# A change to a kernel

A Trainium2 kernel in raw Bass for eight cores. Each change is traced through the code before it is run; then its result is given, and at the end why.

## The inputs

From the reference program:

~~~python
kernel_name = 'mk_seq_postln_d1_jaxref_2048_7a1d29'
def setup_inputs(seed: int = 0):
    np.random.seed(seed)
    _w = jnp.asarray
    def _L0_attn_setup():
        import jax, jax.numpy as jnp
        import numpy as np
        B, T, D = (4, 2048, 2048)
        HS, NH, NG = (128, 16, 4)
        R = NH // NG
        key = jax.random.key(seed)
        ks = jax.random.split(key, 8)
        s = 0.02
        return {'x': jax.random.normal(ks[0], (B, T, D), dtype=jnp.float32), 'WQ': jax.random.normal(ks[1], (HS * NH, D), dtype=jnp.float32) * s, 'bQ': jax.random.normal(ks[2], (HS * NH,), dtype=jnp.float32) * s, 'WK': jax.random.normal(ks[3], (HS * NG, D), dtype=jnp.float32) * s, 'bK': jax.random.normal(ks[4], (HS * NG,), dtype=jnp.float32) * s, 'WV': jax.random.normal(ks[5], (HS * NG, D), dtype=jnp.float32) * s, 'bV': jax.random.normal(ks[6], (HS * NG,), dtype=jnp.float32) * s, 'proj': jax.random.normal(ks[7], (HS * NH, D), dtype=jnp.float32) * s}
    _L0_attn_in = _L0_attn_setup()
    def _L0_ffn_setup():
        import jax, jax.numpy as jnp
        import numpy as np
        B, S, H, I = (1, 64, 2048, 6144)
        def _quantized_matmul(x, w, scale):
            wq = w.astype(jnp.float8_e4m3fn).astype(x.dtype)
            y = jnp.einsum('bsi,io->bso', x, wq)
            return y * scale
        key = jax.random.key(seed)
        ks = jax.random.split(key, 7)
        return {'x': jax.random.normal(ks[0], (B, S, H), dtype=jnp.float32), 'gate_w': jax.random.normal(ks[1], (H, I), dtype=jnp.float32) * 0.02, 'up_w': jax.random.normal(ks[2], (H, I), dtype=jnp.float32) * 0.02, 'down_w': jax.random.normal(ks[3], (I, H), dtype=jnp.float32) * 0.02, 'gate_scale': jax.random.uniform(ks[4], (I,), dtype=jnp.float32, minval=0.5, maxval=1.5), 'up_scale': jax.random.uniform(ks[5], (I,), dtype=jnp.float32, minval=0.5, maxval=1.5), 'down_scale': jax.random.uniform(ks[6], (H,), dtype=jnp.float32, minval=0.5, maxval=1.5)}
    _L0_ffn_in = _L0_ffn_setup()
    _d = {
        "L0_attn_x": _L0_attn_in["x"],
        "L0_attn_WQ": _L0_attn_in["WQ"],
        "L0_attn_bQ": _L0_attn_in["bQ"],
        "L0_attn_WK": _L0_attn_in["WK"],
        "L0_attn_bK": _L0_attn_in["bK"],
        "L0_attn_WV": _L0_attn_in["WV"],
        "L0_attn_bV": _L0_attn_in["bV"],
        "L0_attn_proj": _L0_attn_in["proj"],
        "L0_ffn_gate_w": _L0_ffn_in["gate_w"],
        "L0_ffn_up_w": _L0_ffn_in["up_w"],
        "L0_ffn_down_w": _L0_ffn_in["down_w"],
        "L0_ffn_gate_scale": _L0_ffn_in["gate_scale"],
        "L0_ffn_up_scale": _L0_ffn_in["up_scale"],
        "L0_ffn_down_scale": _L0_ffn_in["down_scale"],
    }
    _x0 = _d["L0_attn_x"]
    _d["L0_attn_x"] = jax.random.normal(jax.random.fold_in(jax.random.key(seed), 1), (4, 2048, 2048), dtype=_x0.dtype)
    del _x0
    return _d
~~~

## The kernel

This version passes the check below. Parts that the changes do not touch are left out, as marked.

~~~python
import contextlib
import itertools
import numpy as np
import ml_dtypes
import concourse.bass as bass
import concourse.mybir as mybir
from concourse.bass_utils import run_bass_kernel_spmd
from concourse.alu_op_type import AluOpType
AF = mybir.ActivationFunctionType
AX = mybir.AxisListType
F32 = mybir.dt.float32
BF16 = mybir.dt.bfloat16
I32 = mybir.dt.int32
ADD, SUB, MUL, MAXOP = AluOpType.add, AluOpType.subtract, AluOpType.mult, AluOpType.max
BAND, BOR = AluOpType.bitwise_and, AluOpType.bitwise_or
INV_SQRT_HS = 0.08838834764831845
B, T, D, I = 4, 2048, 2048, 6144
DC, IC, NQ, NTOK = D // 128, I // 128, 8, 1024
NCORES = 2 * B
CHUNKS = [[0, 3, 4, 7, 8, 11, 12, 15], [1, 2, 5, 6, 9, 10, 13, 14]]
EXT = [256 * (q + 1) for q in range(NQ)]
EXPBITS, HALFBIT = 0x7F800000, 0x00400000
SHIFT = float(2 ** 20)
MAGIC_MIN = 1.5 * 2.0 ** 14
PIECES = [(k, i, p) for i in range(2) for k in "gu" for p in range(2)]
NP_EARLY = len(PIECES)
STEP_P = []
# ... lines 28 to 34 left out
NPC = len(PIECES)
assert NPC == 288
ND_AT = [sum(1 for x in PIECES[:j + 1] if x[0] == "d") for j in range(NPC)]
PIECE = {x: j for j, x in enumerate(PIECES)}
NF0 = 42
SPILL = {x: j for j, x in enumerate((i, h) for i in range(IC) for h in range(2) if h or i >= NF0)}
NX = 96
KV_FIRST = {0: 0, 1: 16, 2: 64, 3: 80}
Q_FIRST = {0: 32, 1: 48}
SQN, XFN, WRN = 6, 4, 4
def phase_of(n):
    for sc, f in KV_FIRST.items():
        if f <= n < f + DC:
            return ("kv", sc, n - f)
    for h, f in Q_FIRST.items():
        if f <= n < f + DC:
            return ("q", h, n - f)
PHASES = [(0, "kv", 0, 0), (16, "kv", 1, 8), (32, "q", 0, 16), (48, "q", 1, 20), (64, "kv", 2, 24), (80, "kv", 3, 32)]
EVICT_AFTER = {f + DC - 1 + 5: (f, kind, k, e0) for f, kind, k, e0 in PHASES if f + DC - 1 + 5 < NX}
EVICT_END = PHASES[-1]
WQ_AT = {12 + (5 * w) // 4: w for w in range(DC)}
RND_A1 = {41: 1, 44: 1, 47: 1, 50: 1, 55: 1, 58: 1, 61: 1, 64: 1}
assert sum(RND_A1.values()) == NP_EARLY
NG = [(EXT[q] + 511) // 512 for q in range(NQ)]
GW = [[min(512, EXT[q] - 512 * g) for g in range(NG[q])] for q in range(NQ)]
G0 = [sum(NG[:q]) for q in range(NQ + 1)]
SCOL = [0, 512, 1024] + [0] * (NQ - 3)
GROUPS = [(q, g) for q in range(NQ) for g in range(NG[q])]
PROJ_AT = [0, 0, 2, 2, 0, 0, 0, 0]
SCORE_AT = [3, 4, 5, 6, 7, None, None, None]
def last_group(n):
    q, g = GROUPS[n]
    return g == NG[q] - 1
def gu_at(i, h):
    return 1 + (i + 2 * h if i < 2 else 2 * i + h)
def build_program():
    nc = bass.Bass("TRN2", target_bir_lowering=False)
    dram = lambda n, s, d, k="ExternalInput": nc.dram_tensor(n, s, d, kind=k).ap()
    x_seq_t = dram("x_seq_t", [D, T], F32)
    x_own_t = dram("x_own_t", [D, NTOK], F32)
    x_own = dram("x_own", [NQ, 128, D], F32)
    wqt = dram("wqt", [D, D], F32)
    wkt = dram("wkt", [D, 512], F32)
# ... lines 78 to 89 left out
    eyeb = dram("eyeb", [128, 128], BF16)
    y = dram("y", [NQ, 128, D], F32, k="ExternalOutput")
    sc_d = dram("sc_d", [48, 128, 2048], BF16, k="Internal")
    sc_x1 = dram("sc_x1", [NQ, 128, D], F32, k="Internal")
    sc_f = dram("sc_f", [2, IC, 128, 1024], BF16, k="Internal")
    es = contextlib.ExitStack()
    BASE = 16512
    def at(n, kb, s, d):
        return nc.alloc_sbuf_tensor_at(n, s, d, offset=BASE + int(kb * 1024))
    def sem(n):
        return es.enter_context(nc.semaphore(n))
    BVI = at("BVI", 0, [128, 512], F32)
    QW = [at(f"QW{p}", 2 + 4 * p, [128, 1024], F32) for p in range(4)]
    QM = [at(f"QM{p}", 18 + 4 * p, [128, 1024], F32) for p in range(2)]
    WG = [at(f"WG{p}", 26 + 8 * p, [128, 2048], BF16) for p in range(2)]
    WU = [at(f"WU{p}", 30 + 8 * p, [128, 2048], BF16) for p in range(2)]
    KH = [at(f"KH{s}", 42 + 16 * s, [128, 2048], BF16) for s in range(4)]
    KL = [at(f"KL{s}", 46 + 16 * s, [128, 2048], BF16) for s in range(4)]
    VH = [at(f"VH{s}", 50 + 16 * s, [128, 2048], BF16) for s in range(4)]
    VL = [at(f"VL{s}", 54 + 16 * s, [128, 2048], BF16) for s in range(4)]
    WKR = [at(f"WKR{i}", 58 + 4 * i, [128, 512], F32) for i in range(WRN)]
    WVR = [at(f"WVR{i}", 60 + 4 * i, [128, 512], F32) for i in range(WRN)]
    WQH = at("WQH", 74, [128, DC * 512], BF16)
    WQL = at("WQL", 90, [128, DC * 512], BF16)
    WQX = [at("WQXa", 106, [128, 2048], F32), at("WQXb", 2, [128, 2048], F32)]
    WQT = at("WQT", 114, [128, 1024], F32)
    WQR = [at(f"WQR{i}", 118 + 2 * i, [128, 512], F32) for i in range(2)]
    QZ = at("QZ", 106, [128, 8 * 2 * 4 * 128], BF16)
    WKH = at("WKH", 122, [128, DC * 512], BF16)
    WKL = at("WKL", 138, [128, DC * 512], BF16)
    WVH = at("WVH", 154, [128, DC * 512], BF16)
    WVL = at("WVL", 170, [128, DC * 512], BF16)
    SQH = [at(f"SQH{i}", 186 + 2 * i, [128, 512], BF16) for i in range(SQN)]
    SQL = [at(f"SQL{i}", 187 + 2 * i, [128, 512], BF16) for i in range(SQN)]
    XF = [at(f"XF{i}", 198 + 2 * i, [128, 512], F32) for i in range(XFN)]
    PSH = at("PSH", 122, [128, 4 * D], BF16)
    PSL = at("PSL", 138, [128, 4 * D], BF16)
# ... lines 127 to 130 left out
    ZHL = at("ZHL", 180, [128, 1024], BF16)
    ZH, ZL = ZHL[:, 0:512], ZHL[:, 512:1024]
    PT = [at(f"PT{i}", 182 + 2 * i, [128, 1024], BF16) for i in range(3)]
    MSK = [at(f"MSK{i}", 188 + i, [128, 512], BF16) for i in range(2)]
    PRJ = [at(f"PRJ{i}", (2, 10, 18, 198)[i], [128, D], F32) for i in range(4)]
    R = [at(f"R{i}", 154 + 8 * i, [128, D], F32) for i in range(2)]
    XNH = [at(f"XNH{i}", 170 + 8 * i, [128, D], BF16) for i in range(2)]
    XNL = [at(f"XNL{i}", 174 + 8 * i, [128, D], BF16) for i in range(2)]
    XO = [at(f"XO{i}", (2, 10, 18, 198, 190, 82, 90, 98)[i], [128, D], F32) for i in range(NQ)]
    XT = [at(f"XT{i}", 42 + 32 * i, [128, 4, 2, DC, 128], BF16) for i in range(2)]
    ZERO = nc.alloc_sbuf_tensor_at("ZERO", [128, 512], BF16, offset=BASE + 196 * 1024)
    GS = [at(f"GS{i}", 190 + 2 * i, [128, 512], F32) for i in range(2)]
    FF = [at(f"FF{i}", 194 + 2 * i, [128, 512], F32) for i in range(2)]
    FO = [at(f"FO{i}", 198 + 2 * i, [128, 1024], BF16) for i in range(2)]
    DO = [at(f"DO{i}", 202 + 2 * i, [128, 1024], BF16) for i in range(2)]
    F0 = [at(f"F0_{i}", 106 + 2 * i, [128, 1024], BF16) for i in range(NF0)]
    WD = [at(f"WD{i}", 2 + 4 * i, [128, 2048], BF16) for i in range(6)]
    DSC = at("DSC", 26, [128, D], F32)
    Y = [at(f"Y{i}", 42 + 8 * i, [128, D], F32) for i in range(4)]
    F0T = at("F0T", 106 + 2 * NF0, [128, 1024 * (IC - NF0)], BF16)
    F1 = [at(f"F1_{g}", (74 if g < 4 else 106) + 8 * g, [128, 4096], BF16) for g in range(12)]
    WDL = WD[0:2] + [at(f"WDL{i}", 106 + 4 * i, [128, 2048], BF16) for i in range(8)] + \
        [at(f"WDL{i}", 34 + 4 * (i - 8), [128, 2048], BF16) for i in range(8, 10)]
    TD = [at(f"TD{i}", 202 + 2 * i, [128, 512], F32) for i in range(2)]
    small = [BASE + 206 * 1024]
    def sm(n, cols, d=F32):
        t = nc.alloc_sbuf_tensor_at(n, [128, cols], d, offset=small[0])
        small[0] += -(-cols * (2 if d == BF16 else 4) // 32) * 32
        assert small[0] <= 229344
        return t
    IDB = sm("IDB", 128, BF16)
    GSC, USC = sm("GSC", IC), sm("USC", IC)
    BQR, BQ8, BQS, BK = sm("BQR", 16), sm("BQ8", 8), sm("BQS", 4), sm("BK", 4)
    NEGM = [sm(f"NEGM{i}", 1) for i in range(2)]
    RS = [sm(f"RS{i}", 4) for i in range(2)]
    RSUM = sm("RSUM", 1)
    RR = [sm(f"RR{i}", 1) for i in range(4)]
    STATS = sm("STATS", 96)
    MV, VE, SD, R0, T1, RSTD, NMR = [sm(n, 8) for n in ("MV", "VE", "SD", "R0", "T1", "RSTD", "NMR")]
    with contextlib.ExitStack() as st:
        PSA = st.enter_context(nc.psum_tensor("PSA", [128, 2048], F32))
        PSB = st.enter_context(nc.psum_tensor("PSB", [128, 2048], F32))
    with contextlib.ExitStack() as st:
        st.enter_context(nc.psum_tensor("PSA_again", [128, 2048], F32))
        TB = [st.enter_context(nc.psum_tensor(f"TB{i}", [128, 1024], BF16)) for i in range(4)]
# ... lines 176 to 193 left out
    s_psh, s_psl = sem("proj_hi"), sem("proj_lo")
    s_xo = [sem(f"xo_in{p}") for p in range(NQ)]
    s_pm, s_ra, s_var, s_sd, s_rstd = sem("out_matmul"), sem("out_added"), sem("var_ready"), sem("std_ready"), sem("rstd_ready")
    s_nh, s_n1, s_nl = sem("xn_hi"), sem("xn_done"), sem("xn_lo")
    s_th = [sem(f"xn_hi_turned{p}") for p in range(2)]
    s_tl = [sem(f"xn_lo_turned{p}") for p in range(2)]
    s_x1o = [sem(f"x1_out{p}") for p in range(2)]
    s_fo = [sem(f"f_out{p}") for p in range(2)]
# ... lines 202 to 210 left out
    def bank_done(e, f, kind, k, b):
        nb = 8 if kind == "kv" else 4
        if b == nb - 1:
            e.wait_ge(s_xd, f + DC)
        else:
            before = sum((7 if p[1] == "kv" else 3) for p in PHASES if p[0] < f)
            e.wait_ge(s_bk7, before + b + 1)
    def qz(q, hl, gg):
        o = ((q * 2 + hl) * 4 + gg) * 128
        return QZ[:, o:o + 128]
    def q_half(h, hl, oc):
        v = QZ[:].rearrange("p (q l g c) -> p q l g c", q=8, l=2, g=4)
        return v[:, 4 * h:4 * h + 4, hl, oc, :]
    def sy(e):
# ... lines 225 to 234 left out
            if n >= XFN:
                e.wait_ge(s_xl, n - XFN + 1)
            src = x_seq_t if kind == "kv" else x_own_t
            e.dma_start(out=XF[n % XFN][:], in_=src[d * 128:(d + 1) * 128, k * 512:(k + 1) * 512]
                        ).then_inc(s_xf[n % XFN], 16)
        e.wait_ge(s_xd, NX - 4)
        for i in range(2):
            e.dma_start(out=MSK[i][:], in_=masks[i]).then_inc(s_msk, 16)
        for q in range(NQ):
            z_turn(e, q)
            if q == 1:
                xo_load(e, 0, s_psl, 1)
                xo_load(e, 1, s_psl, 2)
            if q == 2:
                xo_load(e, 2, s_psl, 3)
                xo_load(e, 3, s_psl, 4)
            if q == 6:
                xo_load(e, 4, s_t, len(GROUPS))
                for t in range(5, NQ):
                    xo_load(e, t, s_pv, len(GROUPS))
        for t in range(NQ):
            e.wait_ge(s_nh, t + 1)
            e.dma_start(out=XT[t // 4][:, t % 4, 0], in_=XNH[t % 2][:], transpose=True).then_inc(s_th[t % 2], 16)
            e.wait_ge(s_n1, t + 1)
            if t < 7:
                e.dma_start(out=sc_x1[t], in_=R[t % 2][:]).then_inc(s_x1o[t % 2], 16)
            e.wait_ge(s_nl, t + 1)
            e.dma_start(out=XT[t // 4][:, t % 4, 1], in_=XNL[t % 2][:], transpose=True).then_inc(s_tl[t % 2], 16)
        e.dma_start(out=sc_x1[7], in_=R[1][:]).then_inc(s_x1o[1], 16)
        for (i, h), m in SPILL.items():
            e.wait_ge(s_fl, 2 * i + h + 1)
            e.dma_start(out=sc_f[h, i], in_=FO[m % 2][:]).then_inc(s_fo[m % 2], 16)
            if i == 46 and h == 1:
                e.wait_ge(s_qd, NPC)
                e.wait_ge(s_st[0], 16 * 48)
                e.wait_ge(s_st[1], 16 * 48)
                for dk in range(6):
                    e.dma_start(out=WD[dk][:], in_=sc_d[dk]).then_inc(s_wd[dk], 16)
                e.wait_ge(s_um, 2 * 47)
                e.dma_start(out=DSC[:], in_=dscb).then_inc(s_ds, 16)
        for m in range(2):
            e.wait_ge(s_fo[m], 16 * (len(SPILL) // 2))
        e.dma_start(out=F0T[:].rearrange("p (i c) -> p i c", c=1024),
                    in_=sc_f[0, NF0:IC].rearrange("i p c -> p i c")).then_inc(s_f0, 16)
        for dk in range(6, 86):
            h, c, g = dk // 48, dk // 12 % 4, dk % 12
            e.wait_ge(s_dt, dk - 5)
            e.dma_start(out=WD[dk % 6][:], in_=sc_d[dk % 48]).then_inc(s_wd[dk % 6], 16)
            if c == 0 and g == 6:
                if h:
                    e.wait_ge(s_yo, 64)
                for t in range(4):
                    e.dma_start(out=Y[t][:], in_=sc_x1[4 * h + t]).then_inc(s_yl, 16)
            if dk in (14, 18, 22, 26):
                f1_load(e, (dk - 14) // 4)
            if 36 + 4 + 6 <= dk < 54:
                f1_load(e, dk - 42)
            if dk == 53:
                y_out(e, 0)
            if dk >= 64 and dk < 74:
                e.dma_start(out=WDL[dk - 62][:], in_=sc_d[dk - 26]).then_inc(s_wl3, 16)
        y_out(e, 1)
        e.wait_ge(s_yo, 16 * 11)
    def z_turn(e, q):
        e.wait_ge(s_zl, q + 1)
        e.dma_start(out=QZ[:, q * 1024:(q + 1) * 1024].rearrange("p (j c) -> p j c", c=128), in_=ZHL[:],
                    transpose=True).then_inc(s_zd, 16)
    def xo_load(e, t, free, n):
        e.wait_ge(free, n)
        e.dma_start(out=XO[t][:], in_=x_own[t]).then_inc(s_xo[t], 16)
    def f1_load(e, g):
        e.dma_start(out=F1[g][:].rearrange("p (i c) -> p i c", c=1024),
                    in_=sc_f[1, 4 * g:4 * g + 4].rearrange("i p c -> p i c")).then_inc(s_f1[g], 16)
    def y_out(e, h):
        for t in range(4):
            if h and t == 3:
                for c in (2, 3):
                    sl = slice(c * 512, (c + 1) * 512)
                    e.wait_ge(s_yv, c - 1)
                    e.dma_start(out=y[7][:, sl], in_=Y[3][:, sl]).then_inc(s_yo, 16)
            else:
                e.wait_ge(s_yn, 4 * h + t + 1)
                e.dma_start(out=y[4 * h + t], in_=Y[t][:]).then_inc(s_yo, 16)
    def gp(e):
        e.dma_start(out=WVR[0][:], in_=wvt[0:128, :]).then_inc(s_wv0, 16)
        for w in range(DC):
            if w < 2:
                e.wait_ge(s_xl, 9 + w)
            else:
                e.wait_ge(s_wqa, w - 1)
            e.dma_start(out=WQX[w % 2][:], in_=wqt[w * 128:(w + 1) * 128, :]).then_inc(s_wq[w % 2], 16)
        def load(j):
            k, i, p = PIECES[j]
            src = {"g": wgate, "u": wup, "d": wdown}[k]
            e.dma_start(out=QW[j % 4][:], in_=src[i][:, p * 1024:(p + 1) * 1024]).then_inc(s_qw[j % 4], 16)
        e.wait_ge(s_wqa, DC)
        for j in range(4):
            load(j)
        for j in range(NP_EARLY):
            e.wait_ge(s_qd, j + 1)
            if j + 4 < NP_EARLY:
                load(j + 4)
        for group in ((0, 1, 2), (3,)):
            for r, gg in itertools.product(range(4), group):
                src = proj[(gg + 4 * r) * 128:(gg + 4 * r + 1) * 128, :]
                if r == 0:
                    if gg == 3:
                        e.wait_ge(s_xl, NX)
                    e.dma_start(out=PRJ[gg][:], in_=src).then_inc(s_pj[gg], 16)
                else:
                    e.wait_ge(s_pj[gg], 16 * r)
                    e.dma_start(out=PRJ[gg][:], in_=src, accum_op=ADD).then_inc(s_pj[gg], 16)
        e.wait_ge(s_ra, 12)
        for j in range(NP_EARLY, NP_EARLY + 4):
            load(j)
        for j in range(NP_EARLY, NPC):
            k, i, p = PIECES[j]
            e.wait_ge(s_qd, j + 1)
            if k == "d":
                m = ND_AT[j] - 1
                e.dma_start(out=sc_d[i][:, p * 1024:(p + 1) * 1024], in_=DO[m % 2][:]).then_inc(s_st[m % 2], 16)
            if j + 4 < NPC:
                load(j + 4)
    def ac(e):
        nv = [0]
        def shift(n, last):
            for j in range(nv[0], min(nv[0] + n, last)):
                e.wait_ge(s_qw[j % 4], 16 * (j // 4 + 1))
                if j >= 2:
                    e.wait_ge(s_qd, j - 1)
                e.activation(QM[j % 2][:], QW[j % 4][:], AF.Copy, bias=0.0, scale=SHIFT).then_inc(s_qv, 1)
            nv[0] = min(nv[0] + n, last)
        e.dma_start(out=XF[0][:], in_=x_seq_t[0:128, 0:512]).then_inc(s_xf[0], 16)
        e.wait_ge(s_zero, 1)
        e.activation(SD[:, 0:1], R0[:, 0:1], AF.Copy)
        def evict_hi(f, kind, k, e0):
            if kind == "kv":
                for b in range(8):
                    bank_done(e, f, kind, k, b)
                    if b < 4:
                        e.activation(KH[k][:, b * 512:(b + 1) * 512], bank[b], AF.Identity,
                                     bias=BK[:, b:b + 1], scale=1.0).then_inc(s_eh, 1)
                    else:
                        e.activation(VH[k][:, (b - 4) * 512:(b - 3) * 512], bank[b], AF.Copy).then_inc(s_eh, 1)
            else:
                if k == 0:
                    e.wait_ge(s_bqs, 1)
                for oc in range(4):
                    bank_done(e, f, kind, k, oc)
                    e.activation(q_half(k, 0, oc), bank[4 * k + oc].rearrange("p (a b) -> p a b", b=128),
                                 AF.Identity, bias=BQS[:, oc:oc + 1], scale=1.0).then_inc(s_eh, 1)
        for n in range(NX):
            if n < DC and n:
                e.wait_ge(s_wr[n % WRN], 32 * (n // WRN + 1) - (16 if n % WRN == 0 else 0))
                e.activation(WKH[:, n * 512:(n + 1) * 512], WKR[n % WRN][:], AF.Copy)
                e.activation(WVH[:, n * 512:(n + 1) * 512], WVR[n % WRN][:], AF.Copy).then_inc(s_wh, 1)
            e.wait_ge(s_xf[n % XFN], 16 * (n // XFN + 1))
            if n >= SQN:
                e.wait_ge(s_xd, n - SQN + 1)
            if n == 5:
                e.wait_ge(s_warm, 1)
            e.activation(SQH[n % SQN][:], XF[n % XFN][:], AF.Copy).then_inc(s_xh, 1)
            if n == 0:
                e.wait_ge(s_wv0, 16)
                e.activation(WVH[:, 0:512], WVR[0][:], AF.Copy).then_inc(s_wh, 1)
            if n == 3:
                for dst, src in ((BQR, bq), (BK, bk), (IDB, eyeb), (GSC, gsc), (USC, usc), (BVI, bvb)):
                    e.dma_start(out=dst[:], in_=src).then_inc(s_const, 16)
            if n - 1 in WQ_AT:
                w = WQ_AT[n - 1]
                e.wait_ge(s_wqr, w + 1)
                e.activation(WQH[:, w * 512:(w + 1) * 512], WQR[w % 2][:], AF.Copy).then_inc(s_wqh, 1)
            if n in EVICT_AFTER:
                e.wait_ge(s_const, 96)
                evict_hi(*EVICT_AFTER[n])
            if n == 38:
                shift(1, NP_EARLY)
            if n in RND_A1:
                shift(1, NP_EARLY)
        evict_hi(*EVICT_END)
        def expo(q, g):
            if g == 0:
                e.wait_ge(s_mx, q + 1)
                if q >= 2:
                    e.wait_ge(s_ph, G0[q - 1])
                    e.wait_ge(s_rr, q - 1)
            w = GW[q][g]
            o = SCOL[q] + g * 512
            e.activation(P32[q % 2][:, g * 512:g * 512 + w], PSA[:, o:o + w], AF.Exp, bias=NEGM[q % 2][:],
                         scale=1.0, accum_out=RS[q % 2][:, g:g + 1]).then_inc(s_ex, 1)
        def pt_copy(q, g):
            n, w = G0[q] + g, GW[q][g]
            e.wait_ge(s_t, n + 1)
            if n >= 3:
                e.wait_ge(s_pv, n - 2)
            e.activation(PT[n % 3][:, 0:2 * w], TB[n % 2][:, 0:2 * w], AF.Copy).then_inc(s_ev, 1)
        expo(0, 0)
        expo(1, 0)
        pt_copy(0, 0)
        expo(2, 0)
        expo(2, 1)
        pt_copy(1, 0)
        for q in range(NQ):
            x = SCORE_AT[q]
            for g in range(NG[q]):
                n = G0[q] + g
                if n + 2 < len(GROUPS):
                    pt_copy(*GROUPS[n + 2])
                if g == 0:
                    for gg in range(sum(PROJ_AT[:q]), sum(PROJ_AT[:q + 1])):
                        e.wait_ge(s_pj[gg], 64)
                        e.activation(PSH[:, gg * D:(gg + 1) * D], PRJ[gg][:], AF.Copy).then_inc(s_psh, 1)
                if x:
                    for k in range(NG[x]) if last_group(n) else ():
                        if k >= min(g, NG[x]):
                            expo(x, k)
                    if not last_group(n) and g < NG[x]:
                        expo(x, g)
            e.wait_ge(s_z, q + 1)
# ... lines 454 to 456 left out
        def norm(t):
            rs, nm = RSTD[:, t % 2:t % 2 + 1], NMR[:, t % 2:t % 2 + 1]
            e.wait_ge(s_rstd, t + 1)
            if t == 1:
                e.wait_ge(s_zd, 16 * NQ)
            if t >= 2:
                e.wait_ge(s_th[t % 2], 16 * (t // 2))
            e.activation(XNH[t % 2][:], R[t % 2][:], AF.Identity, bias=nm, scale=rs).then_inc(s_nh, 1)
            e.activation(R[t % 2][:], R[t % 2][:], AF.Identity, bias=nm, scale=rs).then_inc(s_n1, 1)
        for t in range(NQ):
            e.wait_ge(s_var, t + 1)
            e.activation(SD[:, t % 2:t % 2 + 1], VE[:, t % 2:t % 2 + 1], AF.Sqrt).then_inc(s_sd, 1)
            norm(t)
        def silu(k):
            i, h = k // 2, k % 2
            e.wait_ge(s_gm, gu_at(i, h))
            if k >= 2:
                e.wait_ge(s_f, k - 1)
            e.activation(GS[h][:], bank[4 * (i % 2) + h], AF.Silu, scale=GSC[:, i:i + 1]).then_inc(s_gs, 1)
        def f_hi(k):
            i, h = k // 2, k % 2
            e.wait_ge(s_f, k + 1)
            m = SPILL.get((i, h))
            if m is not None and m >= 2:
                e.wait_ge(s_fo[m % 2], 16 * (m // 2))
            if k == 48:
                e.wait_ge(s_x1o[0], 64)
                e.wait_ge(s_x1o[1], 64)
            e.activation(f_slot(i, h)[:, 0:512], FF[h][:], AF.Copy).then_inc(s_fh, 1)
# ... lines 486 to 510 left out
    def f_slot(i, h):
        m = SPILL.get((i, h))
        return F0[i] if m is None else FO[m % 2]
    def dv(e):
        nr = [0]
        def rnd(n):
            for j in range(nr[0], nr[0] + n):
# ... lines 518 to 531 left out
                e.drain()
                e.scalar_tensor_tensor(w[:], m[:], MAGIC_MIN, w[:], MAXOP, SUB)
                e.drain()
                e.scalar_tensor_tensor(out, m[:], MAGIC_MIN, w[:], MAXOP, SUB).then_inc(s_qd, 1)
            nr[0] += n
        def evict_lo(f, kind, k, e0):
            if kind == "kv":
                for b in range(8):
                    e.wait_ge(s_eh, e0 + b + 1)
                    if b < 4:
                        e.scalar_tensor_tensor(KL[k][:, b * 512:(b + 1) * 512], bank[b], BK[:, b:b + 1],
                                               KH[k][:, b * 512:(b + 1) * 512], ADD, SUB).then_inc(s_el, 1)
                    else:
                        o = (b - 4) * 512
                        e.tensor_tensor(VL[k][:, o:o + 512], bank[b], VH[k][:, o:o + 512], SUB).then_inc(s_el, 1)
            else:
                for oc in range(4):
                    e.wait_ge(s_eh, e0 + oc + 1)
                    e.scalar_tensor_tensor(q_half(k, 1, oc), bank[4 * k + oc].rearrange("p (a b) -> p a b", b=128),
                                           BQS[:, oc:oc + 1], q_half(k, 0, oc), ADD, SUB).then_inc(s_el, 1)
        def wq_lo(w):
            e.wait_ge(s_wqh, w + 1)
            e.tensor_tensor(WQL[:, w * 512:(w + 1) * 512], WQR[w % 2][:], WQH[:, w * 512:(w + 1) * 512], SUB
                            ).then_inc(s_wql, 1)
        e.memset(R0[:], 0.0)
        e.memset(ZERO[:], 0.0).then_inc(s_zero, 1)
        for n in range(NX):
            if n == 0:
                e.wait_ge(s_wr[0], 16)
                e.tensor_copy(WKH[:, 0:512], WKR[0][:])
                e.drain()
                e.tensor_tensor(WKL[:, 0:512], WKR[0][:], WKH[:, 0:512], SUB).then_inc(s_wk0, 1)
                e.wait_ge(s_xh, 1)
                e.tensor_tensor(SQL[0][:], XF[0][:], SQH[0][:], SUB).then_inc(s_xl, 1)
                e.wait_ge(s_wh, 1)
                e.tensor_tensor(WVL[:, 0:512], WVR[0][:], WVH[:, 0:512], SUB).then_inc(s_wl, 1)
                continue
            if n < DC:
                sl = slice(n * 512, (n + 1) * 512)
                e.wait_ge(s_wh, n + 1)
                e.tensor_tensor(WKL[:, sl], WKR[n % WRN][:], WKH[:, sl], SUB)
                e.tensor_tensor(WVL[:, sl], WVR[n % WRN][:], WVH[:, sl], SUB).then_inc(s_wl, 1)
            e.wait_ge(s_xh, n + 1)
            e.tensor_tensor(SQL[n % SQN][:], XF[n % XFN][:], SQH[n % SQN][:], SUB).then_inc(s_xl, 1)
            if n - 2 in WQ_AT:
                wq_lo(WQ_AT[n - 2])
            if n in WQ_AT:
                w = WQ_AT[n]
                wx = WQX[w % 2]
                e.wait_ge(s_wq[w % 2], 16 * (w // 2 + 1))
                if w:
                    e.wait_ge(s_wqr, w)
                e.tensor_tensor(WQT[:], wx[:, 0:1024], wx[:, 1024:2048], ADD).then_inc(s_wqa, 1)
                if w >= 2:
                    e.wait_ge(s_wql, w - 1)
                e.drain()
                e.tensor_tensor(WQR[w % 2][:], WQT[:, 0:512], WQT[:, 512:1024], ADD).then_inc(s_wqr, 1)
            if n == 11:
                e.wait_ge(s_const, 96)
                e.tensor_tensor(BQ8[:], BQR[:, 0:8], BQR[:, 8:16], ADD)
                e.tensor_single_scalar(BVI[:], BVI[:], INV_SQRT_HS, MUL)
                e.drain()
                e.tensor_tensor(BQS[:], BQ8[:, 0:4], BQ8[:, 4:8], ADD).then_inc(s_bqs, 1)
                e.drain()
            if n in EVICT_AFTER:
                evict_lo(*EVICT_AFTER[n])
            if n in RND_A1:
                rnd(1)
        evict_lo(*EVICT_END)
        def rowmax(q):
            e.wait_ge(s_s, q + 1)
            if q >= 2:
                e.wait_ge(s_ex, G0[q - 1])
            e.tensor_reduce(NEGM[q % 2][:], PSA[:, SCOL[q]:SCOL[q] + EXT[q]], AX.X, MAXOP, negate=True
                            ).then_inc(s_mx, 1)
        def p_split(q, first, end):
            for g in range(first, min(end, NG[q])):
                sl = slice(g * 512, g * 512 + GW[q][g])
                e.wait_ge(s_ex, G0[q] + g + 1)
                if q >= 2:
                    e.wait_ge(s_t, G0[q - 2] + min(g, NG[q - 2] - 1) + 1)
                ph, pl = PHh[q % 2], PLl[q % 2]
                e.tensor_copy(ph[:, sl], P32[q % 2][:, sl])
                e.drain()
                e.tensor_tensor(pl[:, sl], P32[q % 2][:, sl], ph[:, sl], SUB).then_inc(s_ph, 1)
            if end < NG[q]:
                return
            e.tensor_reduce(RSUM[:], RS[q % 2][:, 0:NG[q]], AX.X, ADD)
            e.drain()
            e.reciprocal(RR[q % 4][:], RSUM[:])
            e.drain()
            e.tensor_single_scalar(RR[q % 4][:], RR[q % 4][:], INV_SQRT_HS, MUL).then_inc(s_rr, 1)
            e.drain()
        def proj_lo(gg):
            e.wait_ge(s_psh, gg + 1)
            sl = slice(gg * D, (gg + 1) * D)
            e.tensor_tensor(PSL[:, sl], PRJ[gg][:], PSH[:, sl], SUB).then_inc(s_psl, 1)
        rowmax(0)
        rowmax(1)
        p_split(0, 0, 4)
        p_split(1, 0, 4)
        rowmax(2)
        for q in range(NQ):
            for gg in range(sum(PROJ_AT[:q]), sum(PROJ_AT[:q + 1])):
                proj_lo(gg)
            if q + 2 < NQ:
                p_split(q + 2, 0, 3)
            if SCORE_AT[q]:
                rowmax(SCORE_AT[q])
            if q + 2 < NQ and NG[q + 2] > 3:
                p_split(q + 2, 3, 4)
            e.wait_ge(s_pv, G0[q + 1])
            if q:
                e.wait_ge(s_zh, q)
                e.wait_ge(s_zl, q)
            e.scalar_tensor_tensor(Z32[:], z_bank(q), RR[q % 4][:], BVI[:], MUL, ADD).then_inc(s_z, 1)
            e.drain()
            e.wait_ge(s_zh, q + 1)
            e.tensor_tensor(ZL, Z32[:], ZH, SUB).then_inc(s_zl, 1)
        def newton(c, done):
            cc = slice(c, c + 1)
            e.reciprocal(R0[:, cc], SD[:, cc])
            e.drain()
            e.tensor_tensor(T1[:, cc], R0[:, cc], R0[:, cc], MUL)
            e.drain()
            e.tensor_tensor(T1[:, cc], T1[:, cc], VE[:, cc], MUL)
            e.drain()
            e.tensor_scalar(T1[:, cc], T1[:, cc], -0.5, 1.5, MUL, ADD)
            e.drain()
            e.tensor_tensor(RSTD[:, cc], R0[:, cc], T1[:, cc], MUL)
            e.drain()
            e.scalar_tensor_tensor(NMR[:, cc], MV[:, 0:1], -1.0, RSTD[:, cc], MUL, MUL).then_inc(done, 1)
        def xn_lo(t):
            e.wait_ge(s_n1, t + 1)
            if t >= 2:
                e.wait_ge(s_tl[t % 2], 16 * (t // 2))
            e.tensor_tensor(XNL[t % 2][:], R[t % 2][:], XNH[t % 2][:], SUB).then_inc(s_nl, 1)
        for t in range(NQ):
            e.wait_ge(s_xo[t], 16)
            if t >= 2:
                e.wait_ge(s_x1o[t % 2], 16 * (t // 2))
            for c in range(4):
                sl = slice(c * 512, (c + 1) * 512)
                e.wait_ge(s_pm, 4 * t + c + 1)
                e.tensor_tensor(R[t % 2][:, sl], bank[c], XO[t][:, sl], ADD).then_inc(s_ra, 1)
                e.drain()
                e.bn_stats(STATS[:, 6 * c:6 * c + 6], R[t % 2][:, sl])
                if c == 2 and t:
                    xn_lo(t - 1)
            e.drain()
            e.bn_aggr(MV[:, 0:2], STATS[:, 0:24])
            e.drain()
            e.tensor_single_scalar(VE[:, t % 2:t % 2 + 1], MV[:, 1:2], 1e-5, ADD).then_inc(s_var, 1)
            e.wait_ge(s_sd, t + 1)
            e.drain()
            newton(t % 2, s_rstd)
        xn_lo(7)
        for i in range(IC + 1):
            if i:
                for k in (2 * i - 2, 2 * i - 1):
                    h = k % 2
                    e.wait_ge(s_um, gu_at(i - 1, h))
                    e.wait_ge(s_gs, k + 1)
                    if k >= 2:
                        e.wait_ge(s_fh, k - 1)
                        e.wait_ge(s_fl, k - 1)
                    e.scalar_tensor_tensor(FF[h][:], bank[4 * ((i - 1) % 2) + 2 + h], USC[:, i - 1:i], GS[h][:],
                                           MUL, MUL).then_inc(s_f, 1)
                e.drain()
                for k in (2 * i - 2, 2 * i - 1):
                    h = k % 2
                    f = f_slot(i - 1, h)
                    e.wait_ge(s_fh, k + 1)
                    e.tensor_tensor(f[:, 512:1024], FF[h][:], f[:, 0:512], SUB).then_inc(s_fl, 1)
            if i < IC:
                rnd(STEP_P[i] - nr[0])
        def last_tile(e):
            for p in range(2):
                sl = slice(1536 + 256 * p, 1792 + 256 * p)
                cs = slice(256 * p, 256 * p + 256)
                b = bank[last_bank(d_bank(3), 3, cs)]
                e.wait_ge(s_dt, 84 + 4 + p)
                e.tensor_tensor(TD[1][:, cs], b[:, cs], DSC[:, sl], MUL).then_inc(s_de, 1)
                e.drain()
                e.tensor_tensor(Y[3][:, sl], Y[3][:, sl], TD[1][:, cs], ADD)
                e.drain()
            e.bn_stats(STATS[:, 90:96], Y[3][:, 1536:2048])
            e.drain()
            e.bn_aggr(MV[:, 0:2], STATS[:, 72:96])
            e.drain()
            e.tensor_single_scalar(VE[:, 7:8], MV[:, 1:2], 1e-5, ADD).then_inc(s_v2, 1)
            e.wait_ge(s_sd2, 8)
            e.drain()
            newton(7, s_r2)
            e.drain()
            for c in (2, 3):
                sl = slice(c * 512, (c + 1) * 512)
                e.tensor_scalar(Y[3][:, sl], Y[3][:, sl], RSTD[:, 7:8], NMR[:, 7:8], MUL, ADD).then_inc(s_yv, 1)
        for h in range(2):
            if h == 0:
                e.wait_ge(s_ds, 16)
                for m in range(2):
                    e.wait_ge(s_st[m], 16 * 48)
            e.wait_ge(s_yl, 64 * (h + 1))
            for c in range(4):
                sl = slice(c * 512, (c + 1) * 512)
                for t in range(4):
                    if h and c == 3 and t == 3:
                        last_tile(e)
                        continue
                    if h and c == 3:
                        e.wait_ge(s_dt, 84 + t + 1)
                    elif t == 3:
                        e.wait_ge(s_dt, h * 48 + c * 12 + 12)
                    else:
                        e.wait_ge(s_dm, 3 * (4 * h + c) + t + 1)
                    e.tensor_tensor(TD[t % 2][:], bank[d_bank(c) + t], DSC[:, sl], MUL).then_inc(s_de, 1)
                    e.drain()
                    e.tensor_tensor(Y[t][:, sl], Y[t][:, sl], TD[t % 2][:], ADD)
                    e.drain()
                    e.bn_stats(STATS[:, 24 * t + 6 * c:24 * t + 6 * c + 6], Y[t][:, sl])
                    if c == 3:
                        e.drain()
                        e.bn_aggr(MV[:, 0:2], STATS[:, 24 * t:24 * t + 24])
                        e.drain()
                        e.tensor_single_scalar(VE[:, 4 + t:5 + t], MV[:, 1:2], 1e-5, ADD).then_inc(s_v2, 1)
                        e.wait_ge(s_sd2, 4 * h + t + 1)
                        e.drain()
                        newton(4 + t, s_r2)
    def last_bank(b0, t, cs):
        return b0 + t if t < 3 or cs.start == 0 else 4 - b0
    def d_bank(c):
        return 4 * (c % 2)
    def z_bank(q):
        return PSB[:, 1024 + 512 * (q % 2):1536 + 512 * (q % 2)]
    def pe(e):
        e.wait_ge(s_zero, 1)
        for j in range(16):
            mm = e.matmul(bank[7], ZERO[:, 0:128], ZERO[:], start=j == 0, stop=j == 15)
        mm.then_inc(s_warm, 1)
        for n in range(NX):
            kind, k, d = phase_of(n)
            f, _, _, e0 = [p for p in PHASES if p[0] <= n][-1]
            if n == 0:
                e.wait_ge(s_wk0, 1)
            elif n < DC:
                e.wait_ge(s_wl, n + 1)
            if kind == "q":
                e.wait_ge(s_wql, d + 1)
            e.wait_ge(s_xl, n + 1)
            xh, xl = SQH[n % SQN], SQL[n % SQN]
            st, sp = d == 0, d == DC - 1
            if kind == "kv":
                for oc in range(4):
                    if st and k:
                        e.wait_ge(s_el, {1: 0, 2: 16, 3: 24}[k] + oc + 1)
                    sl = slice(d * 512 + oc * 128, d * 512 + (oc + 1) * 128)
# ... lines 789 to 796 left out
                for ss in range(4):
                    if st and k:
                        e.wait_ge(s_el, {1: 4, 2: 20, 3: 28}[k] + ss + 1)
                    sl = slice(ss * 128, (ss + 1) * 128)
# ... lines 801 to 820 left out
        def scores(q):
# ... lines 822 to 825 left out
            for g in range(NG[q]):
# ... lines 827 to 835 left out
                for oc in range(4):
                    kh, kl = KH[g][:, oc * 512:oc * 512 + w], KL[g][:, oc * 512:oc * 512 + w]
                    e.matmul(out, qz(q, 0, oc), kh, start=oc == 0, stop=False)
                    e.matmul(out, qz(q, 0, oc), kl, start=False, stop=False)
                    mm = e.matmul(out, qz(q, 1, oc), kh, start=False, stop=oc == 3 and not last)
                if last:
                    e.matmul(out, IDB[:], MSK[q % 2][:, 0:w], start=False, stop=True).then_inc(s_s, 1)
# ... lines 843 to 855 left out
        def values(q, g):
            n, w = G0[q] + g, GW[q][g]
            e.wait_ge(s_ev, n + 1)
            if g == 0 and q >= 2:
                e.wait_ge(s_z, q - 1)
            nj = w // 128
            out = z_bank(q)
            for j in range(nj):
                ph, pl = PT[n % 3][:, j * 128:(j + 1) * 128], PT[n % 3][:, w + j * 128:w + (j + 1) * 128]
                vh, vl = VH[g][:, j * 512:(j + 1) * 512], VL[g][:, j * 512:(j + 1) * 512]
                e.matmul(out, ph, vh, start=g == 0 and j == 0, stop=False)
                e.matmul(out, ph, vl, start=False, stop=False)
                mm = e.matmul(out, pl, vh, start=False, stop=g == NG[q] - 1 and j == nj - 1)
            mm.then_inc(s_pv, 1)
        scores(0)
# ... lines 871 to 874 left out
        for n, (q, g) in enumerate(GROUPS):
            values(q, g)
            if n + 2 < len(GROUPS):
                p_transpose(*GROUPS[n + 2])
            if g == 0 and SCORE_AT[q]:
                scores(SCORE_AT[q])
        def project(t, cols):
# ... lines 882 to 885 left out
            for c in cols:
                if t:
                    e.wait_ge(s_ra, 4 * (t - 1) + c + 1)
                for gg in range(4):
                    zh, zl = qz(t, 0, gg), qz(t, 1, gg)
# ... lines 891 to 894 left out
                mm.then_inc(s_pm, 1)
        for t in range(NQ):
            project(t, range(4))
        def gate_up(i, k, halves):
# ... lines 899 to 901 left out
            for h in halves:
                if i == 0:
                    e.wait_ge(s_ra, 28 + 2 * k + h + 1)
                    for p in range(2):
                        e.wait_ge(s_th[p], 32 * (h + 1))
                        e.wait_ge(s_tl[p], 32 * (h + 1))
                elif i == 1:
                    e.wait_ge(s_ev, len(GROUPS))
                    e.wait_ge(s_z, NQ)
                elif i >= 2:
                    e.wait_ge((s_gs, s_f)[k], 2 * (i - 2) + h + 1)
# ... lines 913 to 924 left out
        def last_chunk(b0):
            for t, cs in [(t, slice(0, 512)) for t in range(3)] + [(3, slice(0, 256)), (3, slice(256, 512))]:
                for i in range(IC):
                    g, ii = i // 4, i % 4
                    if t == 0 and ii == 0:
                        if g < 2:
                            e.wait_ge(s_wd[g], 16 * 15)
# ... lines 932 to 935 left out
                    out = bank[last_bank(b0, t, cs)][:, cs]
                    if i == 0 and cs.start:
                        e.wait_ge(s_de, 25)
                    e.matmul(out, F1[g][:, o:o + 128], w, start=i == 0, stop=False)
                    mm = e.matmul(out, F1[g][:, o + 512:o + 640], w, start=False, stop=i == IC - 1)
                mm.then_inc(s_dt, 1)
        for h in range(2):
            for c in range(4):
                b0 = d_bank(c)
                if h == 0 and c < 2:
                    e.wait_ge(s_gs, 94 + 2 * c)
                    e.wait_ge(s_f, 94 + 2 * c)
                else:
                    e.wait_ge(s_de, 16 * h + 4 * (c - 1))
                if h and c == 3:
                    last_chunk(b0)
                    continue
                for g in range(12):
                    dk = h * 48 + c * 12 + g
                    e.wait_ge(s_wd[dk % 6], 16 * (dk // 6 + 1))
                    if c == 0 and h:
                        e.wait_ge(s_f1[g], 16)
                    for ii in range(4):
                        i = 4 * g + ii
                        if h == 0 and c == 0:
                            e.wait_ge(s_fl, 2 * i + 1)
                            if i == NF0:
# ... lines 963 to 965 left out
                        for t in range(4):
# ... lines 967 to 969 left out
                            mm = e.matmul(bank[b0 + t], fl, w, start=False, stop=i == IC - 1)
                            if i == IC - 1 and t < 3:
                                mm.then_inc(s_dm, 1)
                    mm.then_inc(s_dt, 1)
# ... lines 974 to 981 left out
def make_core_inputs(X, WQ, bQ, WK, bK, WV, bV, PRJ, GW_, UW, DW, GS_, US, DS):
# ... lines 983 to 986 left out
    def by_column(w):
        return w.reshape(DC, 128, IC, 128).transpose(2, 1, 0, 3).reshape(IC, 128, 2048)
# ... lines 989 to 1010 left out
    for core in range(NCORES):
# ... lines 1012 to 1014 left out
        maps.append({
            "x_seq_t": np.ascontiguousarray(X[b].T),
            "x_own_t": np.ascontiguousarray(own.T),
            "x_own": own.reshape(NQ, 128, D),
            "masks": mask[m], **shared,
        })
    return maps
def assemble_output(results):
    Y = np.zeros((B, T, D), dtype=np.float32)
    for core, res in enumerate(results):
        b, m = core // 2, core % 2
        yc = np.asarray(res["y"]).reshape(NQ, 128, D)
        for lq, j in enumerate(CHUNKS[m]):
            Y[b, j * 128:(j + 1) * 128] = yc[lq]
    return Y
# ... lines 1030 to 1046 left out
~~~

## The check

Each version is built for the chip and then run in the instruction-level simulator with its race detector on. The run must end, and the outputs must be finite and agree with the reference within bounds. A version can fail by a data race, a semaphore race, a deadlock, NaN or inf, wrong values, a read of memory that it has not written, or a refusal by the build. The simulator fills memory that was never written with NaN and refuses most reads of bytes that still belong to an earlier tile. The race detector takes semaphore waits and drains, with what follows from them, as order. Queue order serves between TensorE's matmuls and transposes, except in the row-tile case below; on another engine it does not order a compute instruction's write after an earlier compute instruction's read, whatever the distance. It also counts as data races, when nothing orders them, two engines on one PSUM bank and 32-partition quadrant, reads included; two matmuls from different row tiles of one tiling mode into one bank and quadrant; and two Pool instructions in which different Q7 cores both read or both write the same 16 partitions, the cores being counted from each operand's start partition. A wait on an engine's compute instruction covers its earlier compute instructions. Most reads of SBUF or PSUM bytes last written under another tensor's name are refused, padding included.

## Change 1, to the kernel above

~~~diff
--- before.py
+++ after.py
@@ -327,6 +327,11 @@
             k, i, p = PIECES[j]
             src = {"g": wgate, "u": wup, "d": wdown}[k]
             e.dma_start(out=QW[j % 4][:], in_=src[i][:, p * 1024:(p + 1) * 1024]).then_inc(s_qw[j % 4], 16)
+        def xn_lo(t):
+            e.wait_ge(s_n1, t + 1)
+            if t >= 2:
+                e.wait_ge(s_tl[t % 2], 16 * (t // 2))
+            e.tensor_tensor(XNL[t % 2][:], R[t % 2][:], XNH[t % 2][:], SUB).then_inc(s_nl, 1)
         e.wait_ge(s_wqa, DC)
         for j in range(4):
             load(j)
@@ -344,9 +349,12 @@
                 else:
                     e.wait_ge(s_pj[gg], 16 * r)
                     e.dma_start(out=PRJ[gg][:], in_=src, accum_op=ADD).then_inc(s_pj[gg], 16)
-        e.wait_ge(s_ra, 12)
-        for j in range(NP_EARLY, NP_EARLY + 4):
-            load(j)
+        for t in range(NQ):
+            if t == 4:
+                e.wait_ge(s_ra, 12)
+                for j in range(NP_EARLY, NP_EARLY + 4):
+                    load(j)
+            xn_lo(t)
         for j in range(NP_EARLY, NPC):
             k, i, p = PIECES[j]
             e.wait_ge(s_qd, j + 1)
@@ -661,23 +669,17 @@
             e.tensor_tensor(RSTD[:, cc], R0[:, cc], T1[:, cc], MUL)
             e.drain()
             e.scalar_tensor_tensor(NMR[:, cc], MV[:, 0:1], -1.0, RSTD[:, cc], MUL, MUL).then_inc(done, 1)
-        def xn_lo(t):
-            e.wait_ge(s_n1, t + 1)
-            if t >= 2:
-                e.wait_ge(s_tl[t % 2], 16 * (t // 2))
-            e.tensor_tensor(XNL[t % 2][:], R[t % 2][:], XNH[t % 2][:], SUB).then_inc(s_nl, 1)
         for t in range(NQ):
             e.wait_ge(s_xo[t], 16)
             if t >= 2:
                 e.wait_ge(s_x1o[t % 2], 16 * (t // 2))
+                e.wait_ge(s_nl, t - 1)
             for c in range(4):
                 sl = slice(c * 512, (c + 1) * 512)
                 e.wait_ge(s_pm, 4 * t + c + 1)
                 e.tensor_tensor(R[t % 2][:, sl], bank[c], XO[t][:, sl], ADD).then_inc(s_ra, 1)
                 e.drain()
                 e.bn_stats(STATS[:, 6 * c:6 * c + 6], R[t % 2][:, sl])
-                if c == 2 and t:
-                    xn_lo(t - 1)
             e.drain()
             e.bn_aggr(MV[:, 0:2], STATS[:, 0:24])
             e.drain()
@@ -685,7 +687,6 @@
             e.wait_ge(s_sd, t + 1)
             e.drain()
             newton(t % 2, s_rstd)
-        xn_lo(7)
         for i in range(IC + 1):
             if i:
                 for k in (2 * i - 2, 2 * i - 1):
~~~

### Trace

1. The hunks in order.
   - In `gp`, a helper `xn_lo(t)` is defined. It waits `s_n1`, and `s_tl` for t>=2, then does `tensor_tensor(XNL, R, XNH, SUB)` and increments `s_nl`.
   - In `gp`, `s_ra>=12` and `load(8..11)` move into `for t in range(NQ)` at t==4, with `xn_lo(t)` for every t.
   - In `dv`, the helper is removed, and `e.wait_ge(s_nl, t - 1)` is added for t>=2.
   - In `dv`, the call `xn_lo(t - 1)` at c==2 is removed.
   - In `dv`, `xn_lo(7)` after the loop is removed.

2. Legality on Pool. The operands are `XNL` (bf16 SBUF, [128, 2048]), `R` (F32 SBUF) and `XNH` (bf16 SBUF). The Trainium skill's GPSIMD page bars that engine from PSUM only, and none of these is in PSUM. It also says the ordinary elementwise path computes in fp32, so the low part is the same difference as before. All operands start at partition 0, so core k handles partitions 16k..16k+15 of each, and two Pool instructions never put different cores on the same partitions.

3. Producers of Pool's reads. `norm(t)` on the scalar engine writes `XNH[t % 2]` (`s_nh`), then `R[t % 2]` in place (`s_n1`). Pool waits `s_n1>=t+1`, which covers the earlier `XNH` activation too. At t=0 the value is 1, at t=4 it is 5, at t=7 it is 8. Both tensors are fully written under those names.

4. Is `R[t % 2]` overwritten while Pool still reads it? `dv` at t=2 writes R[0], last read by `xn_lo(0)`. The new wait is `s_nl>=1`, which is `xn_lo(0)` complete. At t=5, `s_nl>=4` covers `xn_lo(3)` on R[1]. At t=7, `s_nl>=6` covers `xn_lo(5)`. The store from R stays guarded by `s_x1o`. Norm's read and write of tile t-2 are implied too, since Pool had waited `s_n1>=t-1`. The added line closes it exactly.

5. Is `XNH[t % 2]` overwritten by `norm(t)` before `xn_lo(t-2)` has read it? `norm` waits `s_th` for the DMA reader only. It also waits `s_rstd>=t+1`, incremented by `newton` of tile t, which follows the `dv` wait `s_nl>=t-1`. For t=2 the chain is xn_lo(0), `s_nl` 1, R adds, `s_rstd` 3, norm(2). It holds likewise at t=7 with `s_nl>=6`.

6. Is `XNL[t % 2]` overwritten under its transpose? Pool at t=2 waits `s_tl[0]>=16`, at t=4 32, at t=6 48; odd tiles use `s_tl[1]` the same way. `sy` starts transpose t only after `s_nl>=t+1`, so the count cannot exceed 16*(t//2) before this instruction. The wait therefore cannot be met by a later DMA's partial increments.

7. First writes over old tenants. XNL0 is 174..178 KiB and XNL1 is 182..186, the latter over PT0 and PT1. PT was read by the tensor engine in `values`, before `project`. Pool's `s_n1` follows `s_rstd`, which follows `s_pm`, so those matmuls are covered. The addresses of P32, PHh and PLl are left out. Their uses by the vector, scalar and tensor engines all come earlier in program than `s_rstd`, `s_n1` and `s_pm` respectively, so the same chain reaches them.

8. What went with the removed vector calls? They gave `dv` a wait `s_n1>=t` within tile t, which could have protected RSTD and NMR column t%2, read by `norm(t-2)`. `newton(t)` still waits `s_sd>=t+1`. That Sqrt comes after `norm(t-1)` on the scalar engine, so a wait on it covers `norm(t-2)`. VE column reuse is covered by the earlier `s_sd` wait of tile t-2. MV and STATS stay within the vector engine with drains after each add and before `bn_aggr`. No reader there is left loose.

9. After the loop, what replaces `xn_lo(7)` as protection for XNH1, XNL1 and R1, now read or written by Pool? F0_i lies at 106+2i, so F0_24 onward overlaps R, and F0_32 to F0_39 overlap XNH/XNL. Pool's `xn_lo(7)` gives `s_nl` 8, then `sy` transposes, then `s_tl[1]` reaches 64. `gate_up` for i==0, h=1 waits `s_tl[p]>=64`. Later gate and up matmuls lead to `s_um`, `s_f`, then `f_hi` on the scalar engine and the low half on the vector engine. So writes over those bytes follow Pool's last access. `f_hi` at k==48 also waits `s_x1o` for the stores. That question ends at the printed `s_tl` wait.

10. The moved loads. Pieces 8..11 go to QW0..3 at 2..18 KiB, over XO0, XO1 and PRJ0, PRJ1. `s_ra>=12` still precedes them, meaning tiles 0..2 have been added. QM at 18..26 overlaps XO2; the shift that writes it waits on `s_qw` from these loads, hence after tile 2. Slot reuse is safe since Pool earlier waited `s_qd` for all eight early pieces. Order of pieces and `s_qw` counts is unchanged.

11. Could the later loads or Pool's new waits deadlock?
   - Before its new loop Pool needs `s_pj` and `s_xl>=96`, neither of which depends on normalization.
   - For t=0 and 1 it needs `s_n1` 1 and 2; `dv` has no `s_nl` wait there.
   - At t=2 `dv` needs `s_nl` 1, already obtainable.
   - At t=4 Pool's `s_ra>=12` was met before `s_n1` reached 3.
   - At t=7 `xn_lo(7)` needs `s_n1` 8 and `s_tl[1]` 48, from tiles 1, 3, 5.
   - `sy` waits `s_nl>=t+1` in tile order, matching Pool's order.
   - The printed norm loops consume no QW piece: the `rnd` calls for pieces 8 on come later in the printed vector code. The scalar side's later shifts are in left-out lines.
   - Pool reaches the `j` loop after tile 7, and `s_qd>=9` comes from the vector engine's later loop. The wait graph has no cycle.

12. Semaphore producers. `s_nl` is incremented only by Pool now, in tile order, one per tile; the vector producer is wholly gone. Final value is 8, matching `sy`'s last wait `t + 1` = 8. Bodies of `project`, `gate_up` and `rnd` are partly left out and are not guessed at.

13. Forecast. No printed line leaves a fault. The riskiest new access is Pool's cross-engine read of R and XNH, against the vector engine's rewrite of R and the scalar engine's rewrite of XNH two tiles later. `e.wait_ge(s_nl, t - 1)` closes it for R, and through `s_rstd` for XNH. The version is expected to pass.

Verdict before the run: it passes the check (chance of passing: 91 in 100).

### Result

The version passed the check. It also gave the right result on a Trainium2 chip.

## Why change 1 passed

A near version failed with a data race:

~~~text
RaceCondition: Single-core race (core 0)
WRITE(R0_125) without proper synchronization with prior op READ(R0_125) which is Pool instruction #46, but this WRITE is only synchronized with Pool instructions through #4.
Prior Instruction I-19444 :  PL TensorTensor out=[dt.bfloat16@XNL0_129_set:[[2048, 128], [1, 2048]]] in=[dt.float32@R0_125_set:[[2048, 128], [1, 2048]], dt.bfloat16@XNH0_127_set:[[2048, 128], [1, 2048]]] op=AluOpType.subtract  update:S[xn_lo]++1
Current Instruction I-14074 : DVE TensorTensor out=[dt.float32@R0_125_set:[[2048, 128], [1, 512]]] in=[dt.float32@PSA_set:[[2048, 128], [1, 512]], dt.float32@XO2_133_set:[[2048, 128], [1, 512]]] op=AluOpType.add  update:S[out_added]++1
~~~

From that version to this one:

~~~diff
--- before.py
+++ after.py
@@ -674,4 +674,5 @@
             if t >= 2:
                 e.wait_ge(s_x1o[t % 2], 16 * (t // 2))
+                e.wait_ge(s_nl, t - 1)
             for c in range(4):
                 sl = slice(c * 512, (c + 1) * 512)
~~~

Moving the subtraction to Pool makes `xn_lo(t - 2)` a cross-engine reader of `R[t % 2]`, which the vector engine rewrites at tile t. Before the change both were on the vector engine, and the `e.drain()` lines after `xn_lo` ordered its read before the later add.

The existing `s_x1o` wait does not replace that order. `sy` issues the store after `s_n1` and only then waits `s_nl` for the same tile, so a finished store of tile t-2 says nothing of Pool's read of that tile.

The added `e.wait_ge(s_nl, t - 1)` does: at t=2 it needs `s_nl` 1, which only the completed `xn_lo(0)` gives.

The near version lacks exactly this line. Its message names a Pool TensorTensor that reads R0 and XNH0, writes XNL0 and updates `xn_lo`, against a DVE add that reads XO2 and writes the first 512 columns of R0. That is `xn_lo(0)` against tile 2, c=0. The rule that the pair needs a wait comes from the message.

The same line also orders `norm(t)`'s rewrite of `XNH[t % 2]`, through the adds, `s_rstd` and the scalar engine's wait on it. No deadlock follows: at t=2 Pool needs only `s_n1` 1 to supply the count.

The trace in hindsight. Step 4 decided it: it found the overwrite of R[0] at t=2 by the vector engine and closed it with `s_nl>=1`, the pair the near version's message names. Step 5 carried that wait on to `XNH`. 

Step 7 rested partly on left-out lines: the addresses of P32, PHh and PLl are not printed. Step 11 left the scalar engine's later shifts open for the same reason, and step 12 the bodies of `project`, `gate_up` and `rnd`. The pass settles these doubts for the checker: no race on the old tenants and no deadlock. The right result on the chip is a separate finding.

When an instruction that reads a two-slot buffer moves to another engine, check that the next writer of each slot is ordered after that reader's completion, by its own wait as for `R` here or through another engine's wait and count as for `XNH`; a store's count from the same slot may stand for an earlier point, as `s_x1o` does here.
